# A change to a kernel

A Trainium2 kernel in raw Bass. Each change is traced through the code before it is run; then its result is given, and at the end why.

## The inputs

From the reference program:

~~~python
kernel_name = 'mk_perceiver_d2_seqx_r8_b15bf7'
~~~

The reference program's inputs, by name, type and shape:

~~~text
x: float32 [1, 64, 128]
ctx_1024: float32 [1, 6272, 128]
L0_xattn_Wq: float32 [128, 128]
L0_xattn_bq: float32 [128]
L0_xattn_Wk: float32 [128, 128]
L0_xattn_bk: float32 [128]
L0_xattn_Wv: float32 [128, 128]
L0_xattn_bv: float32 [128]
L0_xattn_Wo: float32 [128, 128]
L0_xattn_bo: float32 [128]
L0_attn_Wq: float32 [16, 64, 128]
L0_attn_bq: float32 [16, 64]
L0_attn_Wk: float32 [16, 64, 128]
L0_attn_bk: float32 [16, 64]
L0_attn_Wv: float32 [16, 64, 128]
L0_attn_bv: float32 [16, 64]
L0_attn_proj: float32 [1024, 128]
L0_ffn_router_w: float32 [128, 8]
L0_ffn_w1: float32 [8, 128, 128]
L0_ffn_w2: float32 [8, 128, 128]
L0_ffn_shared_gate_up: float32 [128, 256]
L0_ffn_shared_down: float32 [128, 128]
L0_ffn_shared_gate_w: float32 [128, 1]
L1_xattn_Wq: float32 [128, 128]
L1_xattn_bq: float32 [128]
L1_xattn_Wk: float32 [128, 128]
L1_xattn_bk: float32 [128]
L1_xattn_Wv: float32 [128, 128]
L1_xattn_bv: float32 [128]
L1_xattn_Wp: float32 [128, 128]
L1_xattn_bp: float32 [128]
L1_xattn_q_gamma: float32 [8]
L1_xattn_q_beta: float32 [8]
L1_xattn_k_gamma: float32 [8]
L1_xattn_k_beta: float32 [8]
L1_attn_qkv_w: float32 [384, 128]
L1_attn_qkv_b: float32 [384]
L1_attn_proj_w: float32 [128, 128]
L1_attn_proj_b: float32 [128]
L1_ffn_gate_w: float32 [128, 32]
L1_ffn_shared_gate_w: float32 [128, 256]
L1_ffn_shared_up_w: float32 [128, 256]
L1_ffn_shared_down_w: float32 [256, 128]
L1_ffn_routed_gate_w: float32 [32, 128, 256]
L1_ffn_routed_up_w: float32 [32, 128, 256]
L1_ffn_routed_down_w: float32 [32, 256, 128]
~~~

## The kernel

This version passes the check below. Parts that the changes do not touch are left out, as marked.

~~~python
from contextlib import ExitStack
import numpy as np
import concourse.bass as bass
from concourse import mybir
F32 = mybir.dt.float32
F32R = mybir.dt.float32r
U32 = mybir.dt.uint32
ALU = mybir.AluOpType
ACT = mybir.ActivationFunctionType
AX = mybir.AxisListType.X
AX2 = mybir.AxisListType.XY
P = 128
T = 64
D = 128
S = 6272
H = 16
DH = D // H
NG = 4
HG = H // NG
GC = HG * DH
GQ = HG * T
NT = S // P
BT = 4
NB = -(-NT // BT)
CW = BT * P
AUG = DH + 1
SH = 16
SD = 64
NP_ = SH // 2
E0, E1 = 8, 32
F0, F1 = 128, 256
EW = 3 * F1
EPS = 1e-5
XSCALE = DH ** -0.5
QROWS = P
XR = 3 * GC
HR = 64
HC = GC // 2
LO_Q, SHIFT, LO_K = HC, 2 * HC, 3 * HC
KC = [(0, 2), (2, 4), (4, 7), (7, 10), (10, NB)]
KC_LATER = [(0, 2), (2, 6), (6, 10), (10, NB)]
def pieces(G):
    return KC_LATER if G % NG else KC
def landed(G, k):
    return 48 * sum(k < len(pieces(F)) for F in range(G % 2, G + 1, 2))
CTX_PIECES = [0, 512, 1536, 3072, 4608, S]
MAXN = 2 * NB
KEYS_AHEAD = 6
STEPS_OF_GROUP = [[0]] + [[b, b + 1] for b in range(1, NB, 2)]
MAX_BANKS = (4, 5, 7)
ONES = 4
PROBS = 3
LAST = (NG - 1) * NB
def score_pair(b):
    return 2 * (b % 2) if b < LAST else (2 * (LAST % 2), 4, 2 - 2 * (LAST % 2))[(b - LAST) % 3]
def slot_list():
    out = [("shift", 0, 0)]
    for g in range(1, NG):
        out += [("max", g, m) for m in range(0 if g == 1 else 4, MAXN)]
        if g + 1 < NG:
            out += [("max", g + 1, 0), ("max", g + 1, 1), ("shift", g, 0), ("max", g + 1, 2), ("max", g + 1, 3)]
        else:
            out += [("shift", g, 0)]
    return out
SLOTS = slot_list()
EARLY_SLOTS = 1
# ... lines 67 to 79 left out
    return out
STEP_SLOTS = slots_of_steps()
READS_OF_LAYER = NB + len(SLOTS)
def slots_before(l):
    return l * READS_OF_LAYER + NB
STEPS = 2 * (NB + 1)
KEYS_PE = {"att": 1, "x": 3, "q": 5, "probs": 10, "z": 12, "zT": 13, "y2": 16, "h": 18, "hTs": 19, "y3": 22, "sq": 23, "q1": 26}
KEYS_ACT = {"x": 1, "first_v": 2, "v": 6, "z": 13, "x3": 19, "q1": 22}
KEYS_DVE = {"qk": 2, "z": 3, "x2": 4, "h": 5, "y": 7, "x3": 8, "q1": 9}
V_ORDER = list(range(NB - 3)) + [NB - 1, NB - 3, NB - 2]
def v_ring(n):
    return n - 4 if n < NB - 1 else n - 2
def v_schedule(c):
    done = [0, 0, 1, 1, 2, 2] + [2 + min(6, -(-2 * n // 3)) + max(0, 3 * (n - 8) // 4) for n in range(NB)] + [NB]
    at = c + KEYS_AHEAD
    return range(done[at - 1] if at else 0, done[at] if c + 1 < NB else NB)
def v_bank(l, c):
    if l and c == 0:
        return 7
    return 2 + c % 2 if l == 0 else c % 4 if c < NB - 1 else (c - 2) % 4
def width(c):
    return min(CW, S - c * CW)
def tiles(i):
    return min(BT, NT - i * BT)
HE_CHUNKS = [(0, 2), (2, 8), (8, 16), (16, 24), (24, E1)]
FIRST = [("wk0", P, D), ("bk0", P, 1)]
EARLY = [("wv0", P, D), ("wq0x3", P, NG * XR), ("bq0x3", XR, NG), ("wo0", P, D)]
LATE = [("wqa", P, SH * SD), ("wka", P, SH * SD), ("wva", P, SH * SD), ("proja", P, NP_ * D),
        ("bqa", P, NP_), ("bka", P, NP_), ("bva", P, SH),
        ("w1", P, (E0 + 2) * F0), ("w2", P, E0 * D), ("sdown0", P, D), ("router0", P, E0 + 1)]
CONST = [("ident", P, P), ("avg", P, P), ("sel", P, 2 * AUG), ("fold", P, T),
         ("headmask", P, H), ("causal", P, T), ("iota", P, E1), ("cos", T, DH), ("sin", T, DH),
         ("qgb", QROWS, 2), ("kgb", P, 2), ("x", T, D)]
ROWS = [("bv0", T, D), ("bo0", T, D), ("bv1", T, D), ("bp1", T, D), ("bproj1", T, D), ("bqkv1", T, 3 * D)]
# ... lines 114 to 116 left out
PACKS = {"first": FIRST, "early": EARLY, "late": LATE, "const": CONST, "rows": ROWS, "small1": SMALL1, "raw1": RAW1, "tail1": TAIL1}
def words(pack):
    return sum(w for _, _, w in PACKS[pack])
NEAR = (3 * S - words("tail1")) // EW
assert (E1 - NEAR) * EW <= words("first") + words("early") + words("late")
def perceiver(nc, ctxT, packs, experts, out):
    with ExitStack() as ctx:
        def sb(name, shape, dt=F32):
            return ctx.enter_context(nc.sbuf_tensor(name, shape, dt))
        def sem(name):
            return ctx.enter_context(nc.semaphore(name))
        ps = ctx.enter_context(nc.psum_tensor("ps", [P, 8, 512], F32))
# ... lines 129 to 137 left out
        small1 = sb("small1", [P, words("small1")])
# ... lines 139 to 160 left out
        view = {}
# ... lines 162 to 170 left out
        ident = view["ident"]
# ... lines 172 to 177 left out
        sa_q, sa_k, sa_s = flat[:, 0:1024], flat[:, 1024:1536], flat[:, 1536:2048]
# ... lines 179 to 181 left out
        SL = (E0 + 2) // 2
# ... lines 183 to 187 left out
        f1_hT, y2, f1_row = flat[:, 1536:1792], flat[:, 1792:1920], flat[:, 1920:1984]
        def expert(e):
            return arena[:, e * EW:(e + 1) * EW] if e < NEAR else w0[:, (e - NEAR) * EW:(e - NEAR + 1) * EW]
        in_pack = {n: sem("in_" + n) for n in PACKS}
# ... lines 192 to 202 left out
        k_rstd = sem("k_rstd")
        k_scaled = sem("k_scaled")
        v_proj = sem("v_proj")
        v_set = sem("v_set")
# ... lines 207 to 225 left out
        def nth(tag):
            return int(tag[2:]) + 1
        def ev(name):
            if name not in once:
                once[name] = sem(name)
            return once[name]
        block = ctx.enter_context(nc.Block())
        def spread(copy, to, w, n, step=XR):
            tv = to[:, 0:n * P].rearrange("k (g s j c) -> k g s j c", g=n, s=2, c=HC)
            wv = w[:, 0:n * step].rearrange("k (g u c) -> k g u c", g=n, c=HC)
            for p in range(2):
                last = copy(tv[:, :, p], wv[:, :, p].unsqueeze(2).to_broadcast([P, n, HR // HC, HC]))
            return last
        def stack_half(queue, l, g, k, p):
            G = NG * l + g
            b0, b1 = pieces(G)[k]
            a, b = b0 * CW, min(b1 * CW, S)
            queue.wait_ge(k_split, l * NB + min(b1, NB))
            queue.wait_ge(ones_set, 2 if G % 2 == 0 else 2 + ONES)
            if G >= 2:
                queue.wait_ge(scores_done, NB * (G - 2) + b1)
            for r, src in ((0, khi), (LO_Q, khi), (LO_K, klo)):
                to = HR * p + r
                queue.dma_start(kst[to:to + HC, G % 2, a:b].bitcast(F32),
                                src[g * GC + HC * p:g * GC + HC * (p + 1), a:b]).then_inc(in_stack[G % 2][k][p], 16)
        @block.sync
        def _(sp):
            def load(pack):
                t, at = base[pack]
                rmax = max(r for _, r, _ in PACKS[pack])
                sp.dma_start(t[0:rmax, at:at + words(pack)], packs[pack][0:rmax, :]).then_inc(in_pack[pack], 16)
            def stacks(l, g):
                for k in range(len(pieces(g))):
                    stack_half(sp, l, g, k, 0)
            def load_experts(i, e0, e1):
                t, at = (arena, e0 * EW) if e0 < NEAR else (w0, (e0 - NEAR) * EW)
                sp.dma_start(t[:, at:at + (e1 - e0) * EW], experts[:, e0 * EW:e1 * EW]).then_inc(in_exp[i], 16)
            def ctx_piece(i):
                a, b = CTX_PIECES[i], CTX_PIECES[i + 1]
                sp.dma_start(ctx_sb[:, a:b], ctxT[:, a:b]).then_inc(in_ctx[i], 16)
# ... lines 266 to 298 left out
        def _(pool):
            def stack(l, g, k):
                G = NG * l + g
                if g and k:
                    pool.wait_ge(in_stack[G % 2][k - 1][0], landed(G, k - 1))
                stack_half(pool, l, g, k, 1)
            def stacks(l, g):
                for k in range(len(pieces(g))):
                    stack(l, g, k)
            def ones(s, a, b):
                nc.gpsimd.memset(kst[:, s, a:b].bitcast(F32), 1.0).then_inc(ones_set, 1)
            ones(0, 0, S // 2)
            pool.wait_ge(in_pack["const"], 16)
            spread(nc.gpsimd.tensor_copy, rowsof, ident, 1).then_inc(ev("spread0"), 1)
            pool.wait_ge(in_pack["early"], 16)
            spread(nc.gpsimd.tensor_copy, wq0s, view["wq0x3"], NG).then_inc(ev("wq0_spread"), 1)
            ones(0, S // 2, S)
# ... lines 316 to 321 left out
            stacks(0, 1)
            pool.wait_ge(in_pack["raw1"], 16)
            pool.wait_ge(q_ready, 1)
            spread(nc.gpsimd.tensor_copy, rowsof, view["cen"], 1).then_inc(ev("spread1"), 1)
# ... lines 326 to 330 left out
            for c in range(NB):
                a, b = c * CW, c * CW + width(c)
                pool.wait_ge(k_rstd, c + 1)
                nc.gpsimd.tensor_tensor(klo[:, a:b], klo[:, a:b], khi[:, a:b], ALU.mult).then_inc(k_scaled, 1)
                for k, (_, b1) in enumerate(KC):
# ... lines 336 to 340 left out
        def _(act):
            n = [0]
            def link(ins):
                n[0] += 1
                ins.then_inc(act_step, 1)
                act.wait_ge(act_step, n[0])
            act.dma_start(consts[:, :], packs["const"]).then_inc(in_pack["const"], 16)
            nc.scalar.preload_act_table_set("natural_log_exp_and_others")
            def v_out(l, c):
                b = V_ORDER[c] if l else c
                k = tiles(b)
                act.wait_ge(v_proj, l * NB + c + 1)
                nc.scalar.activation(vaug[:, BT * b:BT * b + k, :, 0:DH],
                                     ps[:, v_bank(l, c), 0:k * D].rearrange("p (t h d) -> p t h d", t=k, h=H),
                                     ACT.Copy).then_inc(v_set, 1)
            def keys0(c):
                a, b = c * CW, c * CW + width(c)
                act.wait_ge(k_proj, c + 1)
                nc.scalar.activation(khi[:, a:b].bitcast(F32R), ps[:, c % 2, 0:width(c)], ACT.Identity,
                                     bias=view["bk0"]).then_inc(k_full, 1)
            key_step = [0]
            def keys_until(n):
                for step in range(key_step[0], n):
                    c = step // 2
                    if step % 2 == 0 and c < NB:
                        a, b = c * CW, c * CW + width(c)
                        act.wait_ge(k_proj, NB + c + 1)
                        nc.scalar.activation(klo[:, a:b], ps[:, c % 2, 0:width(c)], ACT.Identity, bias=bk1g[:, 0:1],
                                             scale=view["kgb"][:, 0:1])
                        nc.scalar.activation(khi[:, a:b], ps[:, c % 2, 0:width(c)], ACT.Square,
                                             bias=bk1c[:, 0:1]).then_inc(k_sq, 1)
                    if step % 2 and c >= 1:
                        v = (c - 1) % 2
                        a, b = (c - 1) * CW, (c - 1) * CW + width(c - 1)
                        act.wait_ge(k_var, c)
                        link(nc.scalar.activation(khi[:, a:b], ps[:, 2 + v, 0:b - a], ACT.Ln, bias=eps_col[:, 0:1]))
                        nc.scalar.activation(khi[:, a:b], khi[:, a:b], ACT.Exp, scale=-0.5).then_inc(k_rstd, 1)
                    key_step[0] = step + 1
            def copy_acc(G):
                act.wait_ge(av_done, NB * (G + 1))
                if G >= 1:
                    act.wait_ge(o_ready, G)
                nc.scalar.activation(avsb[:, :], ps[:, 6, 0:GQ], ACT.Copy).then_inc(acc_copied, 1)
            def exps(l):
                for g in range(NG):
                    for i in range(NB):
                        B = (NG * l + g) * NB + i
                        act.wait_ge(scores_done, B + 1)
                        if B >= PROBS:
                            act.wait_ge(av_done, B - PROBS + 1)
                        w = tiles(i) * P
                        b0 = score_pair(g * NB + i)
                        nc.scalar.activation(prob[:, B % PROBS, :, 0:w], ps[:, b0:b0 + 2, 0:w],
                                             ACT.Exp, scale=XSCALE).then_inc(exp_done, 1)
                        if i == 0 and g >= 1:
                            copy_acc(NG * l + g - 1)
                copy_acc(NG * (l + 1) - 1)
            def norm_std(tag):
                act.wait_ge(ln_var, nth(tag))
                link(nc.scalar.activation(lnv[:, 0:1], mv[:, 1:2], ACT.Ln, bias=eps_col[0:T, 0:1]))
                nc.scalar.activation(rstd[:, 0:1], lnv[:, 0:1], ACT.Exp, scale=-0.5).then_inc(ln_std, 1)
            act.wait_ge(ev("eps_set"), 1)
            norm_std("ln0")
            act.wait_ge(in_pack["first"], 16)
            for c in range(-KEYS_AHEAD, NB):
                if c + KEYS_AHEAD < NB:
# ... lines 407 to 409 left out
            exps(0)
            act.wait_ge(ev("l1_weights"), 1)
            for s in range(2):
                for k in range(len(KC)):
                    for p in range(2):
                        act.wait_ge(in_stack[s][k][p], landed(NG - 2 + s, k))
            keys_until(KEYS_ACT["x"])
            norm_std("ln1")
            keys_until(KEYS_ACT["first_v"])
            v_out(1, 0)
            keys_until(KEYS_ACT["v"])
            act.wait_ge(ev("sa0_v"), 1)
            nc.scalar.activation(sa_v[0:T, :], ps[0:T, 4:6, :].rearrange("p a b -> p (a b)"),
                                 ACT.Copy).then_inc(ev("sa0_vs"), 1)
            act.wait_ge(ev("sa0_shifted"), 1)
            nc.scalar.activation(sa_s[:], sa_s[:], ACT.Exp, scale=SD ** -0.5).then_inc(ev("sa0_exp"), 1)
            keys_until(KEYS_ACT["z"])
            norm_std("ln2")
            nc.scalar.preload_act_table_set("exp_and_others")
            act.wait_ge(ev("ffn0_negmax"), 1)
            nc.scalar.activation(stat[:, 0:E0], ps[:, 6, 0:E0], ACT.Exp, bias=stat[:, 8:9], accum_out=stat[:, 9:10])
            nc.scalar.activation(stat[:, 10:11], ps[:, 6, E0:E0 + 1], ACT.Tanh, scale=0.5).then_inc(ev("ffn0_exp"), 1)
            act.wait_ge(ev("ffn0_hidden"), 1)
            nc.scalar.activation(f0_sig[:], ps[:, 4:6, :].rearrange("p a b -> p (a b)")[:, 0:SL * F0],
                                 ACT.Tanh, scale=0.5).then_inc(ev("ffn0_sig"), 1)
            nc.scalar.preload_act_table_set("natural_log_exp_and_others")
            keys_until(KEYS_ACT["x3"])
            norm_std("ln3")
            keys_until(KEYS_ACT["q1"])
            act.wait_ge(ev("q1_var"), 1)
            link(nc.scalar.activation(q_b, ps[:, 6, 256:256 + NG * T], ACT.Ln, bias=eps_col[:, 0:1]))
            nc.scalar.activation(q_b, q_b, ACT.Exp, scale=-0.5).then_inc(ev("q1_std"), 1)
            keys_until(STEPS)
            for c in range(1, NB):
                v_out(1, c)
            exps(1)
            norm_std("ln4")
            act.wait_ge(ev("sa1_shifted"), 1)
            nc.scalar.activation(sa_s[:], sa_s[:], ACT.Exp, scale=DH ** -0.5).then_inc(ev("sa1_exp"), 1)
            act.wait_ge(ev("sa1_pT"), 2)
            nc.scalar.activation(sa_pT[0:T, 512:1024], ps[0:T, 5, :], ACT.Copy).then_inc(ev("sa1_pTs"), 1)
            norm_std("ln5")
            nc.scalar.preload_act_table_set("exp_and_others")
            act.wait_ge(ev("top1"), 1)
            nc.scalar.activation(stat[0:T, 8:9], stat[0:T, 0:1], ACT.Tanh, scale=0.5).then_inc(ev("top1_tanh"), 1)
            act.wait_ge(ev("ffn1_shared"), 1)
            nc.scalar.activation(f1_sig[:, 1, :], ps[0:T, 5, 0:F1], ACT.Tanh, scale=0.5).then_inc(ev("shared_tanh"), 1)
            act.wait_ge(ev("top1_score"), 1)
            act.wait_ge(ev("ffn1_gu"), 1)
            nc.scalar.activation(f1_sig[:, 0, :], ps[0:T, 4, 0:F1], ACT.Tanh, scale=stat[0:T, 11:12]).then_inc(ev("ffn1_sig"), 1)
        @block.vector
        def _(dve):
            n = [0]
            def link(ins):
                n[0] += 1
                ins.then_inc(dve_step, 1)
                dve.wait_ge(dve_step, n[0])
            V = nc.vector
            def norm(tag, copies=1):
                link(V.bn_stats(st6[:, :], x))
                V.bn_aggr(mv[:, :], st6[:, :]).then_inc(ln_var, 1)
                dve.wait_ge(ln_var, nth(tag))
                dve.wait_ge(ln_std, nth(tag))
                V.tensor_scalar(y[:, :], x, mv[:, 0:1], rstd[:, 0:1], ALU.subtract, ALU.mult).then_inc(ln_y, 1)
                dve.wait_ge(ln_ps, nth(tag))
                V.tensor_copy(yT2[:, 0:copies * T].rearrange("p (c t) -> p c t", t=T),
                              ps[:, 7, 0:T].unsqueeze(1).to_broadcast([P, copies, T])).then_inc(ln_yT, 1)
            def row_masks():
                V.tensor_reduce(lowrow[:, 0:1], ident.rearrange("p (s r) -> p s r", s=2)[:, :, LO_Q:LO_Q + HC], AX2, ALU.add, negate=True)
                heads = ident.rearrange("p (r h d) -> p r h d", h=2, d=DH)
                for h in range(HG // 2):
                    last = V.tensor_reduce(hmask[:, h:h + 1], heads[:, :, h, :], AX2, ALU.add)
                link(last)
                for p in range(2):
                    V.memset(hmask[HR * p + SHIFT:HR * p + SHIFT + HC, :], 0.0)
            def stack_queries(q):
                link(V.tensor_copy(q_b.bitcast(F32R), q))
                link(V.scalar_tensor_tensor(q_a, q_b, lowrow[:, 0:1], q, ALU.mult, ALU.add))
                qv = q_a.rearrange("p (g q) -> p g q", g=NG)
                for h in range(HG // 2):
                    last = V.tensor_scalar(qst[:, :, h * T:(h + 1) * T], qv, hmask[:, h:h + 1], None, ALU.mult)
                last.then_inc(q_ready, 1)
            def max_slot(l, s):
                kind, g, m = SLOTS[s]
                bnk = MAX_BANKS[s % 3]
                dve.wait_ge(max_made, slots_before(l) + s + 1)
                if kind == "shift":
                    for p in range(2):
                        r = HR * p + SHIFT
                        last = V.tensor_copy(qst[r:r + 2, g, :], ps[r:r + 2, bnk, p * P:(p + 1) * P])
                    last.then_inc(shift_ready, 1)
                    dve.wait_ge(shift_ready, NG * l + g + 1)
                    dve.sem_inc(max_read, 1)
                    return
                k, p = m // 2, m % 2
                V.reduce_max(mx[:, p, k:k + 1], ps[:, bnk, 0:width(k)], AX).then_inc(max_read, 1)
                if m == MAXN - 1:
                    shift(slots_before(l) + s + 1)
            def max_pair(l, k):
                dve.wait_ge(max_made, l * READS_OF_LAYER + k + 1)
                b0 = 4 + 2 * (k % 2)
                V.tensor_reduce(mx[:, :, k], ps[:, b0:b0 + 2, 0:width(k)], AX, ALU.max).then_inc(max_read, 1)
            def shift(reads):
                dve.wait_ge(max_read, reads)
                link(V.tensor_reduce(mneg[:, :], mx[:, :, :], AX, ALU.max, negate=True))
                link(V.tensor_copy(mhl[:, :, 0].bitcast(F32R), mneg[:, :]))
                V.tensor_tensor(mhl[:, :, 1].bitcast(F32R), mneg[:, :], mhl[:, :, 0], ALU.subtract).then_inc(shift_cols, 1)
            key_step = [0]
            def keys_until(n):
                for c in range(key_step[0], min(n, NB)):
                    a, b = c * CW, c * CW + width(c)
                    dve.wait_ge(k_scaled, c + 1)
                    V.tensor_scalar(khi[:, a:b].bitcast(F32R), klo[:, a:b], view["kgb"][:, 1:2], None,
                                    ALU.add).then_inc(k_full, 1)
                    dve.wait_ge(k_full, NB + c + 1)
                    V.scalar_tensor_tensor(klo[:, a:b], klo[:, a:b], view["kgb"][:, 1:2], khi[:, a:b],
                                           ALU.add, ALU.subtract).then_inc(k_split, 1)
                    key_step[0] = c + 1
            def split(c):
                a, b = c * CW, c * CW + width(c)
                dve.wait_ge(k_full, c + 1)
                V.scalar_tensor_tensor(klo[:, a:b], ps[:, c % 2, 0:width(c)], view["bk0"], khi[:, a:b],
                                       ALU.add, ALU.subtract).then_inc(k_split, 1)
            def cross(l):
                G0 = NG * l
                for k in range(NB):
                    if l == 0 and k + KEYS_AHEAD < NB:
                        split(k + KEYS_AHEAD)
                    if l:
                        keys_until(KEYS_DVE["q1"] + k)
                    max_pair(l, k)
                shift(slots_before(l))
                for s in range(EARLY_SLOTS):
                    max_slot(l, s)
                for n, slots in enumerate(STEP_SLOTS):
                    g, j = divmod(n, len(STEPS_OF_GROUP))
                    for s in slots:
                        max_slot(l, s)
                    if l == 0 and g == NG - 1 and j == 1:
                        dve.wait_ge(ev("l1_wkps"), 1)
                        V.tensor_copy(wk1c[:, :], ps[:, 7, 0:D])
                        V.tensor_copy(bk1c[:, :], ps[:, 7, D:D + 1])
                        V.tensor_tensor(bk1g[:, :], ps[:, 7, D:D + 1], view["kgb"][:, 0:1], ALU.mult)
                        V.tensor_copy(bq1c[:, :], ps[:, 7, D + 1:D + 1 + NG]).then_inc(ev("l1_wk"), 1)
                        spread(V.tensor_copy, wq1s, ps[:, 7, 2 * D:3 * D], NG, GC).then_inc(ev("l1_weights"), 1)
            def cross_out(l, bv, bo, tag):
                dve.wait_ge(o_ready, NG * (l + 1))
                o = ps[0:T, 6, GQ:GQ + H * AUG].rearrange("p (h a) -> p h a", a=AUG)
                link(V.reciprocal(stat[0:T, 0:H], o[:, :, DH]))
                att = y[:, :].rearrange("p (h a) -> p h a", a=DH)
                link(V.tensor_tensor(att, o[:, :, 0:DH], stat[0:T, 0:H].unsqueeze(2).to_broadcast([T, H, DH]), ALU.mult))
                V.tensor_tensor(y[:, :], y[:, :], bv, ALU.add).then_inc(ev(f"{tag}_att"), 1)
                link(V.tensor_tensor(x, x, bo, ALU.add))
                dve.wait_ge(ev(f"{tag}_attps"), 1)
                V.tensor_copy(attT[:, :], ps[:, 6, 0:T]).then_inc(ev(f"{tag}_attT"), 1)
                dve.wait_ge(ev(f"{tag}_proj"), 1)
                link(V.tensor_tensor(x, ps[0:T, 6, 128:256], x, ALU.add))
            def shifted_scores(tag):
                s3 = sa_s[:].rearrange("p (j k) -> p j k", k=T)
                scores3 = ps[:, 6, :].rearrange("p (j k) -> p j k", k=T)
                dve.wait_ge(ev(f"{tag}_scores"), 1)
                link(V.tensor_reduce(stat[:, 0:8], scores3, AX, ALU.max))
                V.tensor_tensor(s3, scores3, stat[:, 0:8].unsqueeze(2).to_broadcast([P, 8, T]),
                                ALU.subtract).then_inc(ev(f"{tag}_shifted"), 1)
            def turned(tag, half):
                dve.wait_ge(ev(f"{tag}_pT"), half + 1)
                V.tensor_copy(sa_pT[0:T, half * 512:(half + 1) * 512], ps[0:T, 4 + half, :]).then_inc(ev(f"{tag}_pTs"), 1)
            V.memset(eps_col[:, :], EPS).then_inc(ev("eps_set"), 1)
            V.memset(ps[:, 6, :], 0.0).then_inc(zeroed, 1)
            dve.wait_ge(in_pack["const"], 16)
            norm("ln0")
            row_masks()
            dve.wait_ge(in_pack["first"], 16)
            split(0)
            dve.wait_ge(in_pack["early"], 16)
            dve.wait_ge(ev("q0_ps"), 1)
            stack_queries(ps[:, 6, 256:256 + NG * T])
            for c in range(1, KEYS_AHEAD):
                split(c)
            cross(0)
            dve.wait_ge(in_pack["rows"], 16)
            cross_out(0, view["bv0"], view["bo0"], "x0")
            norm("ln1")
# ... lines 593 to 599 left out
            V.tensor_tensor(sa_k[:].rearrange("p (j q) -> p j q", q=T), ps[:, 5, :].rearrange("p (j q) -> p j q", q=T),
                            view["bka"].unsqueeze(2).to_broadcast([P, NP_, T]), ALU.add).then_inc(ev("sa0_qk"), 1)
            shifted_scores("sa0")
            keys_until(KEYS_DVE["qk"])
            s3 = sa_s[:].rearrange("p (j k) -> p j k", k=T)
            dve.wait_ge(ev("sa0_exp"), 1)
            link(V.tensor_reduce(stat[:, 8:16], s3, AX, ALU.add))
            link(V.reciprocal(stat[:, 8:16], stat[:, 8:16]))
            V.tensor_tensor(s3, s3, stat[:, 8:16].unsqueeze(2).to_broadcast([P, 8, T]),
                            ALU.mult).then_inc(ev("sa0_probs"), 1)
            turned("sa0", 0)
            turned("sa0", 1)
            keys_until(KEYS_DVE["z"])
            dve.wait_ge(ev("sa0_z"), 1)
            V.tensor_tensor(sa_k[:].rearrange("p (h q) -> p h q", h=SH), ps[:, 6, :].rearrange("p (h q) -> p h q", h=SH),
                            view["bva"].unsqueeze(2).to_broadcast([P, SH, T // 2]), ALU.add).then_inc(ev("sa0_zT"), 1)
            keys_until(KEYS_DVE["x2"])
            dve.wait_ge(ev("sa0_proj"), 1)
# ... lines 618 to 627 left out
            link(V.scalar_tensor_tensor(stat[:, 40:48], view["iota"][:, 0:E0], stat[:, 33:34], stat[:, 40:48],
                                        ALU.is_equal, ALU.add))
            dve.wait_ge(ev("ffn0_exp"), 1)
            link(V.reciprocal(stat[:, 9:10], stat[:, 9:10]))
            link(V.tensor_scalar(stat[:, 9:10], stat[:, 9:10], 0.5, None, ALU.mult))
# ... lines 633 to 734 left out
            EC = 8
# ... lines 736 to 755 left out
            dve.wait_ge(ev("ffn1_d"), 1)
            V.tensor_copy(y2, ps[:, 5, 0:D]).then_inc(ev("ffn1_ds"), 1)
            dve.wait_ge(ev("ffn1_out"), 1)
            V.tensor_tensor(x, ps[0:T, 4, 0:D], x, ALU.add).then_inc(ev("out_ready"), 1)
        @block.tensor
        def _(pe):
            mm = nc.tensor.matmul
            def one(out_, lhsT, rhs, start=True, stop=True):
                return mm(out_, lhsT, rhs, start=start, stop=stop, skip_group_check=True)
            key_step = [0]
            def keys_until(n):
                for step in range(key_step[0], n):
                    c = step // 2
                    if step % 2 == 0 and c < NB:
                        key_chunk(1, c, wk1c[:, :])
                    if step % 2 and c >= 1:
                        var_chunk(c - 1)
                    key_step[0] = step + 1
            def keep_busy(n, bnk=0):
                for _ in range(n):
                    one(ps[:, bnk, 0:2 * P], ident, view["sel"][:, 0:1].to_broadcast([P, 2 * P]))
            def yT_of(tag):
                pe.wait_ge(ln_y, nth(tag))
                nc.tensor.transpose(ps[:, 7, 0:T], y[:, :], ident[0:T, 0:T]).then_inc(ln_ps, 1)
                pe.wait_ge(ln_yT, nth(tag))
            def key_chunk(l, c, w):
                a, b = c * CW, c * CW + width(c)
                if l == 0:
                    for i in range(len(in_ctx)):
                        if CTX_PIECES[i] <= a < CTX_PIECES[i + 1]:
                            pe.wait_ge(in_ctx[i], 16)
                if c >= 2:
                    pe.wait_ge(k_split if l == 0 else k_sq, c - 1)
                one(ps[:, c % 2, 0:width(c)], w, ctx_sb[:, a:b]).then_inc(k_proj, 1)
            def var_chunk(c):
                a, b = c * CW, c * CW + width(c)
                pe.wait_ge(k_sq, c + 1)
                if c >= 2:
                    pe.wait_ge(k_rstd, c - 1)
                one(ps[:, 2 + c % 2, 0:width(c)], view["avg"], khi[:, a:b]).then_inc(k_var, 1)
            def v_chunk(l, c, w):
                ring = c - 2 if l == 0 else v_ring(c)
                if ring >= 0:
                    pe.wait_ge(v_set, l * NB + ring + 1)
                b = V_ORDER[c] if l else c
                for t in range(tiles(b)):
                    a = (BT * b + t) * P
                    last = one(ps[:, v_bank(l, c), t * D:(t + 1) * D], ctx_sb[:, a:a + P], w)
                last.then_inc(v_proj, 1)
            def stack_there(G, k):
                for j, (b0, b1) in enumerate(pieces(G)):
                    if b0 == k:
                        for p in range(2):
                            pe.wait_ge(in_stack[G % 2][j][p], landed(G, j))
            def max_scores(G, k, p, bnk):
                a, b = k * CW, k * CW + width(k)
                r = slice(HR * p, HR * (p + 1))
                return one(ps[:, bnk, 0:width(k)], qst[r, G % NG, :], kst[r, G % 2, a:b])
            def max_slot(l, s):
                kind, g, m = SLOTS[s]
                bnk = MAX_BANKS[s % 3]
                if kind == "shift":
                    pe.wait_ge(shift_cols, NG * l + g + 1)
                elif m % 2 == 0:
                    stack_there(NG * l + g, m // 2)
                pe.wait_ge(max_read, slots_before(l) + max(0, s - 2))
                if kind == "shift":
                    for p in range(2):
                        r = HR * p + SHIFT
                        last = one(ps[r:r + 2, bnk, p * P:(p + 1) * P], mhl[:, p, :], ident)
                    last.then_inc(max_made, 1)
                else:
                    max_scores(NG * l + g, m // 2, m % 2, bnk).then_inc(max_made, 1)
            def max_pair(G, k):
                stack_there(G, k)
                if k >= 2:
                    pe.wait_ge(max_read, G // NG * READS_OF_LAYER + k - 1)
                for p in range(2):
                    last = max_scores(G, k, p, 4 + 2 * (k % 2) + p)
                last.then_inc(max_made, 1)
            def score_order(n, f):
                order = [(f, 0), (f, 1), (1 - f, 0), (f, 2), (1 - f, 1), (f, 3), (1 - f, 2), (1 - f, 3)]
                return [(p, t) for p, t in order if t < n]
            def scores(G, i, first=0):
                B = NB * G + i
                if i == 0:
                    pe.wait_ge(shift_ready, G + 1)
                b = B % (NG * NB)
                if b == LAST + 1:
                    pe.wait_ge(max_read, (G // NG + 1) * READS_OF_LAYER)
                elif b >= 2:
                    pe.wait_ge(exp_done, B - 1 if b <= LAST else B - 2)
                for p, t in score_order(tiles(i), first):
                    a = (BT * i + t) * P
                    r = slice(HR * p, HR * (p + 1))
                    last = one(ps[:, score_pair(b) + p, t * P:(t + 1) * P], kst[r, G % 2, a:a + P], qst[r, G % NG, :])
                last.then_inc(scores_done, 1)
            def weighted(G, i):
                B = NB * G + i
                g = G % NG
                pe.wait_ge(exp_done, B + 1)
                if i == 0 and G >= 1:
                    pe.wait_ge(acc_copied, G)
                for p in range(2):
                    for t in range(tiles(i)):
                        h = HG * g + 2 * p
                        last = one(ps[32 * t:32 * t + 2 * AUG, 6, p * P:(p + 1) * P],
                                   vaug[:, BT * i + t, h:h + 2, :].rearrange("p h a -> p (h a)"),
                                   prob[:, B % PROBS, p, t * P:(t + 1) * P],
                                   start=(i == 0 and p == 0), stop=(i == NB - 1))
                last.then_inc(av_done, 1)
            def gather(G):
                g = G % NG
                pe.wait_ge(acc_copied, G + 1)
                for h in range(HG):
                    c = GQ + (HG * g + h) * AUG
                    last = one(ps[0:T, 6, c:c + AUG], avsb[:, h * T:(h + 1) * T],
                               view["sel"][:, (h % 2) * AUG:(h % 2 + 1) * AUG], start=False)
                last.then_inc(o_ready, 1)
            def cross(l):
                G0 = NG * l
                if l == 0:
                    keep_busy(2)
                else:
                    v_chunk(1, NB - 2, view["wv1"])
                for s in range(EARLY_SLOTS):
                    max_slot(l, s)
                if l == 0:
                    keep_busy(1)
                else:
                    v_chunk(1, NB - 1, view["wv1"])
                    pe.wait_ge(v_set, NB + NB - 3)
                before = []
                for n, slots in enumerate(STEP_SLOTS):
                    g, j = divmod(n, len(STEPS_OF_GROUP))
                    here = [(G0 + g, i) for i in STEPS_OF_GROUP[j]]
                    left = list(slots)
                    for G, i in here:
                        other = 0
                        if left and SLOTS[left[0]][0] == "max" and (g, j) != (0, 0):
                            other = 1 - SLOTS[left[0]][2] % 2
                            max_slot(l, left.pop(0))
                        if G == NG and i == 1:
                            pe.wait_ge(v_set, 2 * NB)
                        scores(G, i, other)
                    upto = 2 if left and SLOTS[left[0]][0] == "max" else 1
                    for s in left[:upto]:
                        max_slot(l, s)
                    for G, i in before:
                        weighted(G, i)
                    for s in left[upto:]:
                        max_slot(l, s)
                    if j == 1 and g >= 1:
                        gather(G0 + g - 1)
                    if l == 0 and g == NG - 1 and j == 1:
                        pe.wait_ge(in_pack["raw1"], 16)
                        pe.wait_ge(max_read, READS_OF_LAYER)
                        one(ps[:, 7, 0:D], view["wk1"], view["cen"])
                        one(ps[:, 7, D:D + 1], view["cen"], view["bk1"])
                        pe.wait_ge(ev("spread1"), 1)
                        one(ps[:, 7, D + 1:D + 1 + NG], rowsof[0:XR, :],
                            view["bq1x3"])
                        one(ps[:, 7, 2 * D:3 * D], view["wq1"], view["cen"]).then_inc(ev("l1_wkps"), 1)
                    before = here
                if l:
                    keep_busy(2, 7)
                for G, i in before:
                    weighted(G, i)
                if l:
                    keep_busy(1, 7)
                gather(G0 + NG - 1)
            def cross_out(w, tag):
                pe.wait_ge(ev(f"{tag}_att"), 1)
                nc.tensor.transpose(ps[:, 6, 0:T], y[:, :], ident[0:T, 0:T]).then_inc(ev(f"{tag}_attps"), 1)
                pe.wait_ge(ev(f"{tag}_attT"), 1)
                one(ps[0:T, 6, 128:256], attT[:, :], w).then_inc(ev(f"{tag}_proj"), 1)
            def causal_mask(tag):
                pe.wait_ge(ln_var, nth(tag))
                one(ps[:, 6, :], ident, view["causal"].unsqueeze(1).to_broadcast([P, 8, T]), stop=False)
            def turn_probs(tag, ready, steps=(0, 0), busy=0):
                keys_until(steps[0])
                pe.wait_ge(ev(ready), 1)
                for j in range(8):
                    last = nc.tensor.transpose(ps[0:T, 4 + j // 4, (j % 4) * P:(j % 4 + 1) * P], sa_s[:, j * T:(j + 1) * T], ident)
                    if j % 4 == 3:
                        last.then_inc(ev(f"{tag}_pT"), 1)
                keys_until(steps[1])
                keep_busy(busy)
                pe.wait_ge(ev(f"{tag}_pTs"), 2)
            pe.wait_ge(in_pack["first"], 16)
            key_chunk(0, 0, view["wk0"])
            pe.wait_ge(in_pack["const"], 16)
            yT_of("ln0")
            pe.wait_ge(in_pack["early"], 16)
            pe.wait_ge(zeroed, 1)
            pe.wait_ge(ev("spread0"), 1)
# ... lines 952 to 956 left out
            for c in range(-KEYS_AHEAD, NB):
# ... lines 958 to 963 left out
                for v in v_schedule(c):
                    v_chunk(0, v, view["wv0"])
            pe.wait_ge(v_set, NB)
            pe.wait_ge(v_ones, 1)
            pe.wait_ge(ones_set, 2 + ONES)
# ... lines 969 to 974 left out
            yT_of("ln1")
            pe.wait_ge(in_pack["late"], 16)
            for w, bnk in (("wqa", 4), ("wka", 5)):
                for h in range(SH):
                    last = one(ps[64 * (h % 2):64 * (h % 2) + 64, bnk, (h // 2) * T:(h // 2 + 1) * T],
                               view[w][:, h * SD:(h + 1) * SD], yT[:, :])
            last.then_inc(ev("sa0_q"), 1)
            pe.wait_ge(in_pack["small1"], 16)
            v_chunk(1, 0, view["wv1"])
            keys_until(KEYS_PE["q"])
            pe.wait_ge(ev("sa0_qk"), 1)
            for j in range(NP_):
                last = one(ps[:, 6, j * T:(j + 1) * T], sa_q[:, j * P:(j + 1) * P], sa_k[:, j * T:(j + 1) * T],
                           start=False)
            last.then_inc(ev("sa0_scores"), 1)
            for k in range(2):
                last = one(ps[0:T, 4 + k, :], yT[:, :], view["wva"][:, k * 512:(k + 1) * 512])
            last.then_inc(ev("sa0_v"), 1)
            turn_probs("sa0", "sa0_probs", (KEYS_PE["probs"], KEYS_PE["z"]))
            pe.wait_ge(ev("sa0_vs"), 1)
            for h in range(SH):
                for u in range(2):
                    q0 = (h // 2) * P + (h % 2) * T
                    last = one(ps[64 * u:64 * u + 64, 6, h * (T // 2):(h + 1) * (T // 2)],
                               sa_v[0:T, h * SD:(h + 1) * SD], sa_pT[0:T, q0 + u:q0 + T:2])
            last.then_inc(ev("sa0_z"), 1)
            keys_until(KEYS_PE["zT"])
            pe.wait_ge(ev("sa0_zT"), 1)
            pe.wait_ge(v_set, NB + 1)
            zT = sa_k[:].rearrange("p (s r) -> p r s", r=NP_)
            for r in range(NP_):
                last = one(ps[0:T, 7, 0:D], zT[:, r, :], view["proja"][:, r * D:(r + 1) * D],
                           start=(r == 0), stop=(r == NP_ - 1))
            last.then_inc(ev("sa0_proj"), 1)
            keys_until(KEYS_PE["y2"])
            yT_of("ln2")
            one(ps[:, 6, 0:E0 + 1], yT2[:, :], view["router0"]).then_inc(ev("ffn0_logits"), 1)
            hid = ps[:, 4:6, :].rearrange("p a b -> p (a b)")
            for a, b in ((0, 512), (512, SL * F0)):
                for hh in range(2):
                    last = one(hid[64 * hh:64 * hh + 64, a:b], yT[:, :], view["w1"][:, hh * SL * F0 + a:hh * SL * F0 + b])
            last.then_inc(ev("ffn0_hidden"), 1)
            keys_until(KEYS_PE["h"])
            pe.wait_ge(ev("ffn0_h"), 1)
            nc.tensor.transpose(ps[:, 6, 64:64 + T], f0_h[0:T, (SL - 1) * F0:SL * F0], ident[0:T, 0:T])
            for k in range(SL - 1):
                last = nc.tensor.transpose(ps[:, 7, k * P:(k + 1) * P], f0_h[:, k * F0:(k + 1) * F0], ident)
            last.then_inc(ev("ffn0_hT"), 1)
            keys_until(KEYS_PE["hTs"])
            pe.wait_ge(ev("ffn0_hTs"), 1)
            for e in range(E0 + 1):
# ... lines 1026 to 1029 left out
            keys_until(KEYS_PE["y3"])
            yT_of("ln3")
            for g in range(NG):
                last = one(ps[:, 6, g * T:(g + 1) * T], wq1s[:, g * P:(g + 1) * P], yT[:, :])
            last.then_inc(ev("q1_ps"), 1)
            keys_until(KEYS_PE["sq"])
            pe.wait_ge(ev("q1_sq"), 1)
            one(ps[:, 6, 256:256 + NG * T], view["avg"], q_b).then_inc(ev("q1_var"), 1)
            keys_until(KEYS_PE["q1"])
            pe.wait_ge(q_ready, 2)
            for c in range(NB):
                max_pair(NG, c)
                if c == 0:
                    keys_until(STEPS)
                    pe.wait_ge(k_sq, NB)
                if c >= 3:
                    if c == 4:
                        pe.wait_ge(k_rstd, NB)
                    v_chunk(1, c - 2, view["wv1"])
            cross(1)
            keep_busy(2)
            cross_out(view["wp1"], "x1")
            keep_busy(4)
            yT_of("ln4")
            pe.wait_ge(in_pack["tail1"], 16)
            one(ps[0:T, 4, 0:2 * D], yT[:, :], view["wqkv1"][:, 0:2 * D]).then_inc(ev("sa1_qkps"), 1)
            one(ps[0:T, 5, 0:D], yT[:, :], view["wqkv1"][:, 2 * D:3 * D]).then_inc(ev("sa1_vps"), 1)
# ... lines 1057 to 1077 left out
            pe.wait_ge(ev("sa1_o"), 1)
            nc.tensor.transpose(ps[:, 6, 0:T], y[:, :], ident[0:T, 0:T]).then_inc(ev("sa1_oT"), 1)
            pe.wait_ge(ev("sa1_oTs"), 1)
            one(ps[0:T, 6, 128:256], attT[:, :], view["wproj1"]).then_inc(ev("sa1_proj"), 1)
# ... lines 1082 to 1085 left out
            pe.wait_ge(ev("top1_index"), 1)
            one(ps[:, 7, 0:T], stat[0:T, 9:10].to_broadcast([T, P]), ident[0:T, 0:T]).then_inc(ev("index_row"), 1)
            for hh in range(2):
                last = one(ps[64 * hh:64 * hh + 64, 5, 0:F1], yT[:, :], view["sgu1"][:, hh * F1:(hh + 1) * F1])
# ... lines 1090 to 1120 left out
            pe.wait_ge(ev("ffn1_ds"), 1)
            one(ps[0:T, 4, 0:D], view["fold"], y2).then_inc(ev("ffn1_out"), 1)
def _constants():
    c = {}
# ... lines 1125 to 1130 left out
    c["cen3"] = np.concatenate([np.tile(cen[:, g * GC:(g + 1) * GC], (1, 3)) for g in range(NG)], axis=1)
# ... lines 1132 to 1138 left out
    c["iota"] = np.tile(np.arange(E1, dtype=np.float32), (P, 1))
# ... lines 1140 to 1146 left out
def _blocks(w, n):
    return w.reshape(n, P, -1).transpose(1, 0, 2).reshape(P, -1)
def _layout(i):
    a = dict(_constants())
    rep = lambda v: np.broadcast_to(v[None, :], (T, v.shape[0]))
    g3 = lambda w: np.concatenate([np.tile(w[:, g * GC:(g + 1) * GC], (1, 3)) for g in range(NG)], axis=1)
    b3 = lambda b: np.tile(b.reshape(NG, GC).T, (3, 1))
# ... lines 1154 to 1160 left out
    a["bva"] = np.tile(i["L0_attn_bv"].T, (2, 1))
# ... lines 1162 to 1173 left out
    gb = np.stack([np.tile(i["L1_xattn_q_gamma"], H), np.tile(i["L1_xattn_q_beta"], H)], axis=1)
    a["qgb"] = gb[:QROWS]
    a["kgb"] = np.stack([np.tile(i["L1_xattn_k_gamma"], H), np.tile(i["L1_xattn_k_beta"], H)], axis=1)
# ... lines 1177 to 1188 left out
    gate = i["L1_ffn_routed_gate_w"].transpose(1, 0, 2)
# ... lines 1190 to 1193 left out
def kernel(**inputs):
    import concourse.bacc as _bacc
    from concourse.bass_utils import run_bass_kernel_spmd as _run
    i = {k: np.asarray(v) for k, v in inputs.items()}
    ctxT, packs, experts = _layout(i)
    arrays = {"in_ctxT": ctxT, "in_experts": experts, **{"in_" + n: a for n, a in packs.items()}}
    nc = _bacc.Bacc("TRN2", target_bir_lowering=False, num_devices=1)
    aps = {n: nc.dram_tensor(n, a.shape, mybir.dt.from_np(a.dtype), kind="ExternalInput").ap() for n, a in arrays.items()}
    out = nc.dram_tensor("out", (T, D), F32, kind="ExternalOutput").ap()
    perceiver(nc, aps["in_ctxT"], {n: aps["in_" + n] for n in packs}, aps["in_experts"], out)
    r = _run(nc, [arrays], core_ids=[0])
    return r.results[0]["out"].reshape(1, T, D)
~~~

## The check

Each version is built for the chip and then run in the instruction-level simulator with its race detector on. The run must end, and the outputs must be finite and agree with the reference within bounds. A version can fail by a data race, a semaphore race, a deadlock, NaN or inf, wrong values, a read of memory that it has not written, or a refusal by the build. The simulator fills memory that was never written with NaN and refuses most reads of bytes that still belong to an earlier tile.

## Change 1, to the kernel above

~~~diff
--- before.py
+++ after.py
@@ -83,9 +83,11 @@
 def slots_before(l):
     return l * READS_OF_LAYER + NB
 STEPS = 2 * (NB + 1)
-KEYS_PE = {"att": 1, "x": 3, "q": 5, "probs": 10, "z": 12, "zT": 13, "y2": 16, "h": 18, "hTs": 19, "y3": 22, "sq": 23, "q1": 26}
-KEYS_ACT = {"x": 1, "first_v": 2, "v": 6, "z": 13, "x3": 19, "q1": 22}
-KEYS_DVE = {"qk": 2, "z": 3, "x2": 4, "h": 5, "y": 7, "x3": 8, "q1": 9}
+KEYS_PE = {"att": 1, "x": 3, "q": 6, "probs": 9, "z": 11, "zT": 12, "y2": 14, "h": 17, "hTs": 18, "y3": 21, "sq": 22, "q1": 26}
+KEYS_ACT = {"x": 1, "v": 6, "z": 12, "gate": 13, "x3": 18, "q1": 22}
+KEYS_DVE = {"qk": 1, "probs": 2, "z": 3, "x2": 4, "h": 5, "y": 6, "x3": 7, "q1": 9}
+EARLY_V = (7, 6, 5)
+LATER_V = NB - 2 - len(EARLY_V)
 V_ORDER = list(range(NB - 3)) + [NB - 1, NB - 3, NB - 2]
 def v_ring(n):
     return n - 4 if n < NB - 1 else n - 2
@@ -94,9 +96,9 @@
     at = c + KEYS_AHEAD
     return range(done[at - 1] if at else 0, done[at] if c + 1 < NB else NB)
 def v_bank(l, c):
-    if l and c == 0:
-        return 7
-    return 2 + c % 2 if l == 0 else c % 4 if c < NB - 1 else (c - 2) % 4
+    if l == 0:
+        return 2 + c % 2
+    return EARLY_V[c] if c < len(EARLY_V) else c % 4 if c < NB - 1 else (c - 2) % 4
 def width(c):
     return min(CW, S - c * CW)
 def tiles(i):
@@ -415,16 +417,15 @@
                         act.wait_ge(in_stack[s][k][p], landed(NG - 2 + s, k))
             keys_until(KEYS_ACT["x"])
             norm_std("ln1")
-            keys_until(KEYS_ACT["first_v"])
-            v_out(1, 0)
             keys_until(KEYS_ACT["v"])
+            act.wait_ge(ev("sa0_shifted"), 1)
+            nc.scalar.activation(sa_s[:], sa_s[:], ACT.Exp, scale=SD ** -0.5).then_inc(ev("sa0_exp"), 1)
             act.wait_ge(ev("sa0_v"), 1)
             nc.scalar.activation(sa_v[0:T, :], ps[0:T, 4:6, :].rearrange("p a b -> p (a b)"),
                                  ACT.Copy).then_inc(ev("sa0_vs"), 1)
-            act.wait_ge(ev("sa0_shifted"), 1)
-            nc.scalar.activation(sa_s[:], sa_s[:], ACT.Exp, scale=SD ** -0.5).then_inc(ev("sa0_exp"), 1)
             keys_until(KEYS_ACT["z"])
             norm_std("ln2")
+            keys_until(KEYS_ACT["gate"])
             nc.scalar.preload_act_table_set("exp_and_others")
             act.wait_ge(ev("ffn0_negmax"), 1)
             nc.scalar.activation(stat[:, 0:E0], ps[:, 6, 0:E0], ACT.Exp, bias=stat[:, 8:9], accum_out=stat[:, 9:10])
@@ -433,14 +434,17 @@
             nc.scalar.activation(f0_sig[:], ps[:, 4:6, :].rearrange("p a b -> p (a b)")[:, 0:SL * F0],
                                  ACT.Tanh, scale=0.5).then_inc(ev("ffn0_sig"), 1)
             nc.scalar.preload_act_table_set("natural_log_exp_and_others")
+            v_out(1, 0)
+            v_out(1, 1)
             keys_until(KEYS_ACT["x3"])
             norm_std("ln3")
             keys_until(KEYS_ACT["q1"])
+            v_out(1, 2)
             act.wait_ge(ev("q1_var"), 1)
             link(nc.scalar.activation(q_b, ps[:, 6, 256:256 + NG * T], ACT.Ln, bias=eps_col[:, 0:1]))
             nc.scalar.activation(q_b, q_b, ACT.Exp, scale=-0.5).then_inc(ev("q1_std"), 1)
             keys_until(STEPS)
-            for c in range(1, NB):
+            for c in range(len(EARLY_V), NB):
                 v_out(1, c)
             exps(1)
             norm_std("ln4")
@@ -607,6 +611,7 @@
             link(V.reciprocal(stat[:, 8:16], stat[:, 8:16]))
             V.tensor_tensor(s3, s3, stat[:, 8:16].unsqueeze(2).to_broadcast([P, 8, T]),
                             ALU.mult).then_inc(ev("sa0_probs"), 1)
+            keys_until(KEYS_DVE["probs"])
             turned("sa0", 0)
             turned("sa0", 1)
             keys_until(KEYS_DVE["z"])
@@ -771,9 +776,9 @@
                     if step % 2 and c >= 1:
                         var_chunk(c - 1)
                     key_step[0] = step + 1
-            def keep_busy(n, bnk=0):
+            def keep_busy(n, bnk=0, w=2 * P):
                 for _ in range(n):
-                    one(ps[:, bnk, 0:2 * P], ident, view["sel"][:, 0:1].to_broadcast([P, 2 * P]))
+                    one(ps[:, bnk, 0:w], ident, view["sel"][:, 0:1].to_broadcast([P, w]))
             def yT_of(tag):
                 pe.wait_ge(ln_y, nth(tag))
                 nc.tensor.transpose(ps[:, 7, 0:T], y[:, :], ident[0:T, 0:T]).then_inc(ln_ps, 1)
@@ -883,8 +888,8 @@
                 if l == 0:
                     keep_busy(1)
                 else:
-                    v_chunk(1, NB - 1, view["wv1"])
                     pe.wait_ge(v_set, NB + NB - 3)
+                    keep_busy(1, 3)
                 before = []
                 for n, slots in enumerate(STEP_SLOTS):
                     g, j = divmod(n, len(STEPS_OF_GROUP))
@@ -899,12 +904,19 @@
                             pe.wait_ge(v_set, 2 * NB)
                         scores(G, i, other)
                     upto = 2 if left and SLOTS[left[0]][0] == "max" else 1
-                    for s in left[:upto]:
+                    for k, s in enumerate(left[:upto]):
                         max_slot(l, s)
+                        if n == 0 and k:
+                            keep_busy(1, 3)
                     for G, i in before:
                         weighted(G, i)
-                    for s in left[upto:]:
+                    for k, s in enumerate(left[upto:]):
                         max_slot(l, s)
+                        if n == 0 and k == 0:
+                            if l:
+                                v_chunk(1, NB - 1, view["wv1"])
+                            else:
+                                keep_busy(1, 3)
                     if j == 1 and g >= 1:
                         gather(G0 + g - 1)
                     if l == 0 and g == NG - 1 and j == 1:
@@ -979,8 +991,6 @@
                     last = one(ps[64 * (h % 2):64 * (h % 2) + 64, bnk, (h // 2) * T:(h // 2 + 1) * T],
                                view[w][:, h * SD:(h + 1) * SD], yT[:, :])
             last.then_inc(ev("sa0_q"), 1)
-            pe.wait_ge(in_pack["small1"], 16)
-            v_chunk(1, 0, view["wv1"])
             keys_until(KEYS_PE["q"])
             pe.wait_ge(ev("sa0_qk"), 1)
             for j in range(NP_):
@@ -1000,7 +1010,6 @@
             last.then_inc(ev("sa0_z"), 1)
             keys_until(KEYS_PE["zT"])
             pe.wait_ge(ev("sa0_zT"), 1)
-            pe.wait_ge(v_set, NB + 1)
             zT = sa_k[:].rearrange("p (s r) -> p r s", r=NP_)
             for r in range(NP_):
                 last = one(ps[0:T, 7, 0:D], zT[:, r, :], view["proja"][:, r * D:(r + 1) * D],
@@ -1014,8 +1023,13 @@
                 for hh in range(2):
                     last = one(hid[64 * hh:64 * hh + 64, a:b], yT[:, :], view["w1"][:, hh * SL * F0 + a:hh * SL * F0 + b])
             last.then_inc(ev("ffn0_hidden"), 1)
+            pe.wait_ge(in_pack["small1"], 16)
+            v_chunk(1, 0, view["wv1"])
+            pe.wait_ge(ev("ffn0_exp"), 1)
+            v_chunk(1, 1, view["wv1"])
             keys_until(KEYS_PE["h"])
             pe.wait_ge(ev("ffn0_h"), 1)
+            pe.wait_ge(v_set, NB + 2)
             nc.tensor.transpose(ps[:, 6, 64:64 + T], f0_h[0:T, (SL - 1) * F0:SL * F0], ident[0:T, 0:T])
             for k in range(SL - 1):
                 last = nc.tensor.transpose(ps[:, 7, k * P:(k + 1) * P], f0_h[:, k * F0:(k + 1) * F0], ident)
@@ -1033,19 +1047,22 @@
                 last = one(ps[:, 6, g * T:(g + 1) * T], wq1s[:, g * P:(g + 1) * P], yT[:, :])
             last.then_inc(ev("q1_ps"), 1)
             keys_until(KEYS_PE["sq"])
+            v_chunk(1, 2, view["wv1"])
             pe.wait_ge(ev("q1_sq"), 1)
             one(ps[:, 6, 256:256 + NG * T], view["avg"], q_b).then_inc(ev("q1_var"), 1)
             keys_until(KEYS_PE["q1"])
+            keep_busy(2, 7)
+            pe.wait_ge(v_set, NB + len(EARLY_V))
             pe.wait_ge(q_ready, 2)
             for c in range(NB):
                 max_pair(NG, c)
                 if c == 0:
                     keys_until(STEPS)
                     pe.wait_ge(k_sq, NB)
-                if c >= 3:
-                    if c == 4:
-                        pe.wait_ge(k_rstd, NB)
-                    v_chunk(1, c - 2, view["wv1"])
+                if c == 2:
+                    pe.wait_ge(k_rstd, NB)
+                for v in range(LATER_V * c // NB, LATER_V * (c + 1) // NB):
+                    v_chunk(1, len(EARLY_V) + v, view["wv1"])
             cross(1)
             keep_busy(2)
             cross_out(view["wp1"], "x1")
~~~

### Trace

1. The diff, in order:
   - The KEYS_* counts move. EARLY_V=(7,6,5) and LATER_V are new.
   - `v_bank` puts layer-1 chunks 0, 1, 2 in banks 7, 6, 5.
   - ACT: the softmax exp goes ahead of the sa_v copy. There is a new `gate` key step. `v_out(1,0)` and `v_out(1,1)` follow `ffn0_sig`, and `v_out(1,2)` follows the `q1` keys. The late loop starts at 3.
   - DVE: a `probs` key step is added.
   - PE `keep_busy`: a width argument is added.
   - PE `cross`: `v_chunk(1,12)` moves into step n=0, and new `keep_busy(1, 3)` calls write bank 3.
   - PE main: chunk 0 and its `small1` wait move after `ffn0_hidden`; chunk 1 follows `ffn0_exp`; chunk 2 precedes the `q1_sq` wait. `v_set` waits move or are added. Chunks 3 to 10 are spread over the max pairs, and the `k_rstd` wait moves from c=4 to c=2.

2. Constants. NT=49, NB=13, STEPS=28, LATER_V=13-2-3=8. Layer-1 banks by chunk are 0:7, 1:6, 2:5, 3:3, 4:0, 5:1, 6:2, 7:3, 8:0, 9:1, 10:2, 11:3, 12:2. Every chunk is projected once: 0 to 2 early, 3 to 10 in the max loop, 11 and 12 in `cross(1)`. ACT's `v_out` order is 0, 1, 2, 3..12, so `v_set` and `v_proj` counts agree.

3. Does moving chunks 0 and 1 deadlock or collide? PE issues `ffn0_hidden`, then chunk 0 into bank 7. `yT_of("ln2")` ended with a wait on `ln_yT`, so DVE has read bank 7 by then. Chunk 1 goes to bank 6 after `ffn0_exp`, which follows both ACT reads of the logits. DVE's reads of the logits are in lines left out; `ffn0_negmax` precedes the exp, but the rest cannot be seen. ACT reaches `v_out(1,0)` after `ffn0_sig`, whose wait `ffn0_hidden` has already been incremented. PE then waits `v_set, NB + 2` before transposing into banks 6 and 7. No cycle appears.

4. Chunk 2 in bank 5. ACT reads it after its key steps below 22. PE has issued steps 0 to 21 before `v_chunk(1, 2)`, so `k_proj` 24 and `k_var` 10 exist for ACT steps 20 and 21. `max_pair(NG, 0)` writes banks 4 and 5 after `v_set, NB + len(EARLY_V)`, which is 16. That count covers chunk 2. Bank 5's earlier users in the ffn0 output lines are partly left out.

5. The exp and sa_v swap. PE issues sa0_scores before sa0_v, and DVE's sa0_shifted depends on sa0_scores alone. `turn_probs` writes banks 4 and 5 after `sa0_probs`. Does ACT's sa_v copy still precede that write? `sa0_probs` follows `sa0_exp`, which now comes before the copy, so `sa0_probs` no longer implies `sa0_vs`. PE's wait on `sa0_vs` stands after `turn_probs`. In between, the transposes `ps[0:T, 4 + j // 4, ...]` write the same partitions 0 to 63 of banks 4 and 5 that `sa_v[0:T, :]` is copied from. The key steps between do not visibly cover it either: `keys_until(9)` on PE runs steps 6 to 8. Step 8 is `key_chunk(1, 4)`, waiting `k_sq` 3, and the last `var_chunk` (step 7) is chunk 2, waiting `k_sq` 3 and `k_rstd` 1. ACT increments `k_sq` 3 at its step 4, below `KEYS_ACT["v"]`=6, so before the copy. DVE's `sa0_probs` waits for `sa0_exp` and its own work, and the `k_scaled` 1 that DVE waits for in `keys_until(1)` follows only `k_rstd` 1, which ACT also raises before the copy. The copy is thus unordered with the transposes: a write-after-read race on banks 4 and 5. The usual timing (copy starts while DVE normalises) may hide the damage, but nothing enforces it.

6. The max loop. Trips of `range(8*c//13, 8*(c+1)//13)`: c=0 gives none; c=1 gives v=0, chunk 3; c=2 gives none (16//13=1, 24//13=1); c=12 gives v=7, chunk 10. So chunk 3, in bank 3, is issued at c=1, before `if c == 2: pe.wait_ge(k_rstd, NB)`. Who used bank 3 last? `var_chunk(11)` wrote it (2 + 11 % 2), and ACT's step 25 reads it with the Ln, then raises `k_rstd` to 12 in this layer's count.

7. Does another wait cover that Ln? `v_ring(3)` is -1, so `v_chunk` waits on nothing. `max_pair(4, 1)`: no piece of KC starts at 1, and k<2 skips `max_read`. At c=0, `keys_until(STEPS)` issues `var_chunk(12)`, waiting `k_sq` 13 and `k_rstd` 11; 11 means chunk 10, in bank 2. `k_sq` 13 is raised at ACT step 24, before step 25. `v_set` 16 and `q_ready` 2 come from ACT code before its steps 22 to 27. In `stack_half`, piece 0 of the key stack needs `k_split` only of chunks 0 and 1. Nothing orders the Ln of bank 3 before PE's write: a second race. The Trainium skill's PSUM page makes simultaneous TensorE-write and ScalarE-read of one bank and quadrant a collision error.

8. `keep_busy(1, 3)` in `cross(1)`. `v_chunk(1, NB - 2)` has put chunk 11 in bank 3. PE then waits `v_set, NB + NB - 3`=23, meaning chunks 0 to 9 are out. Chunk 11 is out only at 25. The keep-busy matmul writes columns 0 to 255 of bank 3, where tiles 0 and 1 of chunk 11 sit. Could the `max_slot` before it delay it? That covers only `max_made`, `max_read` and `shift_cols` traffic with DVE, not ACT's `v_out(1,11)`. So ACT's read of bank 3 is unordered with PE's overwrite. If the overwrite comes first, vaug receives ident times a column of sel instead of V.

9. Chunk 12 in bank 2 waits `v_set` 24, which covers chunk 10. `scores` at i=0 uses banks 0 and 1, whose chunks 8 and 9 are covered by 23; scores at i=1 wait `v_set` 26. In layer 0, bank 3 is idle after `v_set, NB`, until the i=1 scores, which PE itself writes later. These close. The `keep_busy(2, 7)` writes bank 7 after chunk 0 was copied (`v_set` 15) and after `yT_of("ln3")` completed its read.

10. Weighing: no deadlock and no illegal operand was found; all new matmuls write within one bank from SBUF operands. Three PSUM write-after-read pairs between PE and ACT lack an order: the sa_v copy against the transposes, the Ln of bank 3 against chunk 3, and chunk 11 against the keep-busy matmul. The last two rest wholly on printed lines and hold on every schedule as missing order. Wrong values could follow from the chunk-11 overwrite, but the race detector should object to the unordered accesses first, so a data race is expected.

Verdict before the run: it fails with a data race (chance of passing: 3 in 100).

### Result

The version failed with a data race.

~~~text
PsumBankConflict: PSUM bank conflict (core 0): PE WRITE(ps) and the earlier Activation READ(ps) both use PSUM bank 4, partitions 0-31, and nothing orders them: the earlier instruction is Activation instruction #99 and engine PE is only synchronized with Activation instructions through #98.
Prior Instruction I-821 : ACT Activation wait:S[sa0_v]>=1 out=[dt.float32@prob_set+2048:[[3072, 64], [1, 1024]]] in=[dt.float32@ps_set+2048:[[4096, 64], [1, 1024]], 0, 1, 0] func=ActivationFunctionType.Copy  update:S[sa0_vs]++1
Current Instruction I-3315 :  PE Matmult wait:S[sa0_probs]>=1 out=[dt.float32@ps_set+2048:[[4096, 64], [1, 128]]] in=[dt.float32@consts_set:[[598, 128], [1, 128]], dt.float32@prob_set+1536:[[3072, 128], [1, 64]]] start_tensor_calc=True stop_tensor_calc=True is_transpose=True tile_size=(128, 64) tile_position=(0, 0) 
~~~

## Trying a fix

Step 5 found it: PE I-3315 is the first transpose, writing bank 4 after `sa0_probs`; Activation I-821 (#99) is the `sa_v` copy, and PE knows only #98. The `sa0_vs` wait must precede `turn_probs`. Steps 7 and 8 are mended too, by waits on `k_rstd` and `v_set`.

~~~diff
--- before.py
+++ after.py
@@ -889,5 +889,5 @@
                     keep_busy(1)
                 else:
-                    pe.wait_ge(v_set, NB + NB - 3)
+                    pe.wait_ge(v_set, NB + NB - 1)
                     keep_busy(1, 3)
                 before = []
@@ -1001,6 +1001,7 @@
                 last = one(ps[0:T, 4 + k, :], yT[:, :], view["wva"][:, k * 512:(k + 1) * 512])
             last.then_inc(ev("sa0_v"), 1)
+            keys_until(KEYS_PE["probs"])
+            pe.wait_ge(ev("sa0_vs"), 1)
             turn_probs("sa0", "sa0_probs", (KEYS_PE["probs"], KEYS_PE["z"]))
-            pe.wait_ge(ev("sa0_vs"), 1)
             for h in range(SH):
                 for u in range(2):
@@ -1060,5 +1061,5 @@
                     keys_until(STEPS)
                     pe.wait_ge(k_sq, NB)
-                if c == 2:
+                if c == 1:
                     pe.wait_ge(k_rstd, NB)
                 for v in range(LATER_V * c // NB, LATER_V * (c + 1) // NB):
~~~

Each PE write now follows ACT's read: the transposes follow the copy, chunk 3 follows the last Ln, and count 25 covers chunk 11 before either bank 3 keep-busy. ACT needs no later PE work to raise these counts, so no deadlock is expected. The open risks are left-out readers of banks 5 and 6, and whether step 0 holds enough slots for chunk 12 to be issued. Chance of passing: 83 in 100.

The patched version passed the check.

The run confirms that the patched version passes; it was not run on a chip. The `sa0_vs` hunk cures the reported race. It gives up the overlap of the transposes with the copy. The hunks for steps 7 and 8 are not proven, since no run tested either alone. `k_rstd` 12 would suffice for chunk 3, so waiting for `NB` at `c == 1` over-orders. The `keep_busy` before the scores could use bank 0 instead, but the one in step n=0 comes after the i=0 scores have filled banks 0 and 1, so in bank 3 it would still need an order after ACT's read of chunk 11.

## Why change 1 failed

The deciding rule is one order between engines per bank and quadrant. It is in the message and in the Trainium skill's PSUM page, which says that an overlap raises `PSUM_COLLISION` and spoils the read.

Before the change the copy stood ahead of the exp on ACT, so `sa0_probs` also implied that the copy was over.

On a chip the copy may well end while DVE normalises, so harm is possible but not run.

The trace in hindsight. Step 5 decided it: the message names the pair it found. Its remark on usual timing is a guess. Step 10's "wholly on printed lines" is too strong for step 7: `q_ready` 2 is raised by DVE, not by ACT code, in a layer-1 call that is left out, and part of the SP queue's code is left out too.

No run tests steps 7 and 8 by themselves. On the printed lines both stand on recount: the failing version has waited only for `k_rstd` 11 when chunk 3 enters bank 3, and `v_set` 23 does not reach chunk 11. The patched version waits for 13 and 25.

Step 2's claim that chunk 12 is issued in `cross(1)` rests on the unprinted `slots_of_steps`. The passing run bears it out, since the wait for `v_set` 26 could not end otherwise. Steps 3 and 4 meet left-out readers.

To carry over. When two instructions on one engine are swapped, list every later wait on the second one's semaphore that also stood for the first one's end. Then check that each later access by another engine that conflicts with the first one's is still ordered after that end, by a wait of its own or through a chain of waits.
